# A change to a kernel

A Trainium2 kernel in raw Bass. Each change is traced through the code before it is run; then its result is given, and at the end why.

## The inputs

From the reference program:

~~~python
kernel_name = 'mk_dlrm_tower_d1_rec_r8_9e22c7'
~~~

The reference program's inputs, by name, type and shape:

~~~text
dense_ctx: float32 [2048, 16]
ids: int32 [2048, 40]
tbl_0: float32 [1250, 32]
tbl_1: float32 [1250, 32]
tbl_2: float32 [12500, 32]
tbl_3: float32 [1250, 32]
tbl_4: float32 [1250, 32]
tbl_5: float32 [12500, 32]
tbl_6: float32 [1000, 32]
tbl_7: float32 [12500, 32]
tbl_8: float32 [1250, 32]
tbl_9: float32 [12500, 32]
tbl_10: float32 [1250, 32]
tbl_11: float32 [125000, 32]
tbl_12: float32 [12500, 32]
tbl_13: float32 [125000, 32]
tbl_14: float32 [1250, 32]
tbl_15: float32 [12500, 32]
tbl_16: float32 [125000, 32]
tbl_17: float32 [125000, 32]
tbl_18: float32 [12500, 32]
tbl_19: float32 [125000, 32]
tbl_20: float32 [1250, 32]
tbl_21: float32 [1250, 32]
tbl_22: float32 [12500, 32]
tbl_23: float32 [1000, 32]
tbl_24: float32 [12500, 32]
tbl_25: float32 [125000, 32]
tbl_26: float32 [1000, 32]
tbl_27: float32 [12500, 32]
tbl_28: float32 [1250, 32]
tbl_29: float32 [12500, 32]
tbl_30: float32 [1000, 32]
tbl_31: float32 [1250, 32]
tbl_32: float32 [1000, 32]
tbl_33: float32 [12500, 32]
tbl_34: float32 [1000, 32]
tbl_35: float32 [1000, 32]
tbl_36: float32 [1250, 32]
tbl_37: float32 [12500, 32]
tbl_38: float32 [1250, 32]
tbl_39: float32 [1000, 32]
W_top1: float32 [796, 512]
b_top1: float32 [512]
W_top2: float32 [512, 256]
b_top2: float32 [256]
W_top3: float32 [256, 1]
L0_rec_W: float32 [780, 32, 32]
~~~

## The kernel

This version passes the check below.

~~~python
from contextlib import ExitStack
import concourse.bass as bass
from concourse import mybir
F32 = mybir.dt.float32
F32R = mybir.dt.float32r
I32 = mybir.dt.int32
ALU = mybir.AluOpType
ACT = mybir.ActivationFunctionType
P = 128
BATCH, FIELDS, EMB = 2048, 40, 32
DENSE = 16
H1, H2 = 512, 256
TILES = BATCH // P
CHUNK = 2 * P
CHUNKS = BATCH // CHUNK
O1, O2 = H1 // P, H2 // P
BLOCK, SMALL = 16, 8
HOT = (6, 23, 26, 30)
HOTS = len(HOT)
ORDER = [f for f in range(FIELDS) if f not in HOT] + list(HOT)
GATHERED = FIELDS - HOTS
GROUP = 8
GROUPS = 5
A1, A2, B1, B2, S1 = range(GROUPS)
GROUP_SIZE = [GROUP, GROUP, GROUP, GROUP, SMALL - HOTS]
RAWS, ETS = 6, 3
QUARTER = 4
V_A, V_B, V_S, V_ROW = 0, 24, 48, 60
VOCAB, PART = 1000, 125
PARTS = VOCAB // PART
PAIRS = HOTS // 2
HOT_RING = 3
SLOTS = 25
PIECES, A_BANKS = 2 * SLOTS, 3
CLASSES = 7
CLASS_OF = [s // 4 for s in range(24)] + [6]
CLASS_END = [3, 7, 11, 15, 19, 23, 24]
ROWS = [120, 128, 120, 128, 128, 128, 112]
BUF_OF = [0, 1, 0, 1, 0, 1, 2]
OWN, CROSS = (0, 2), (1, 3, 4, 5)
HALVED = (1, 4)
HALF = EMB // 2
Z_BANKS = 2
def sources_of_slot(s):
    k, at = CLASS_OF[s], s % 4
    if k in OWN:
        base = 0 if k == 0 else BLOCK
        n = 8 if at < 2 else 7
        return [(base + 4 * at + u, 256 * u, [base + (4 * at + u + 1 + i) % BLOCK for i in range(n)]) for u in range(4)]
    if k in CROSS:
        first = {1: BLOCK, 3: BLOCK + GROUP, 4: 2 * BLOCK, 5: 2 * BLOCK}[k] + 2 * at
        base = BLOCK if k == 5 else 0
        return [(first + u, 512 * u, [base + i for i in range(BLOCK)]) for u in range(2)]
    out = []
    for j in range(SMALL):
        n = 4 if j < 4 else 3
        out.append((2 * BLOCK + j, 128 * j if j < 4 else 512 + 96 * (j - 4),
                    [2 * BLOCK + (j + 1 + i) % SMALL for i in range(n)]))
    return out
def k_base(s):
    k, at = CLASS_OF[s], s % 4
    if k in OWN and at > 1:
        return 64 + 28 * (at - 2)
    return 0 if k == 6 else 32 * at
SOURCES = [sources_of_slot(s) for s in range(SLOTS)]
W_WIDTH = [sum(EMB * len(x[2]) for x in SOURCES[s]) for s in range(SLOTS)]
W_AT = [sum(W_WIDTH[:s]) for s in range(SLOTS + 1)]
assert len({frozenset((j, i)) for x in SOURCES for j, _, met in x for i in met}) == FIELDS * (FIELDS - 1) // 2
assert W_AT[SLOTS] == FIELDS * (FIELDS - 1) // 2 * EMB
HI_AT = [-9, -7, -2, 2, 8]
T_AT = [-8, -6, -1, 3, 9]
COPY_AT = [-7, -5, 0, 4, 10]
V_AT = [-5, -4, -1, 3, 11]
V_LAST = [4, 4, 5, 5, 6]
ET_FROM = [0, 2, 4, 10, 16]
ET_LAST = [9 - SLOTS, 15 - SLOTS, 24 - SLOTS, 1, 3]
HOT_AT = [[-23 + 3 * k for k in range(PARTS)], [1 + 2 * k for k in range(PARTS)]]
HOT_COPY_AT = [0, 16]
HOT_FIRST = [[9 * p + k for k in range(PARTS)] for p in range(PAIRS)]
HOT_FIRST_COPY_AT = [8, 17]
HOT_FROM = [18, 19]
HOT_V_AT = 18
HOT_V_COPY_AT = [19, SLOTS + 1]
SUM_AT = [[end + 2 + i for i in range(4)] for end in CLASS_END[:6]] + [[29]]
Z_COPY_AT = [9, 13, 17, 21, 25, 29, 30]
R_AT = [[16, 17], [18, 19], [20, 21], [22, 23], [26, 27], [30, 31], [32, 33]]
R_FIRST = [[26, 26], [27, 27], [28, 28], [29, 29], [30, 30], [31, 31], [32, 33]]
R_RELU_AT = 34
T2_AT = [35, 36]
T2_RELU_AT = 37
T3_AT, Y_AT = 38, 39
DENSE_AT = 12
W_AHEAD = 14
STAGE = 6
FIRST = -W_AHEAD - 2
END = TILES * SLOTS
LAST = END + Y_AT - SLOTS + 1
def groups_at(n, at):
    return [(t, g) for g in range(GROUPS) for t in [(n - at[g]) // SLOTS]
            if (n - at[g]) % SLOTS == 0 and 0 <= t < TILES]
def tile_at(n, at):
    t, rest = divmod(n - at, SLOTS)
    return t if rest == 0 and 0 <= t < TILES else None
def hot_at(n):
    out = []
    for p in range(PAIRS):
        for k in range(PARTS):
            c, rest = divmod(n - HOT_AT[p][k], 2 * SLOTS)
            if rest == 0 and 0 < c < CHUNKS:
                out.append((c, p, k))
            if n == HOT_FIRST[p][k]:
                out.append((0, p, k))
    return out
def hot_copies_at(n):
    out = [(0, p) for p in range(PAIRS) if n == HOT_FIRST_COPY_AT[p]]
    for p in range(PAIRS):
        c, rest = divmod(n - HOT_COPY_AT[p], 2 * SLOTS)
        if rest == 0 and 0 < c < CHUNKS:
            out.append((c, p))
    return out
def chunk_at(n, at):
    c, rest = divmod(n - at, 2 * SLOTS)
    return c if rest == 0 and 0 <= c < CHUNKS else None
def sums_at(n):
    out = []
    for k in range(CLASSES):
        count = 8 if k == 6 else HALF if k in HALVED else EMB
        for i, at in enumerate(SUM_AT[k]):
            if (t := tile_at(n, at)) is not None:
                out.append((t, k, range(count * i // len(SUM_AT[k]), count * (i + 1) // len(SUM_AT[k])), count))
    return out
def rows_gathered(q):
    return 16 * sum(GROUP_SIZE[r % GROUPS] for r in range(q % RAWS, q + 1, RAWS))
HELD_BEFORE = [4 - CLASSES, 5 - CLASSES, 0, 1, 2, 3, 6 - CLASSES]
def build(nc, ids, ids_hot, tables, w, dense, w1, b1, w2, b2, w3, ident, pick, rows, out):
    with ExitStack() as ctx:
        def sb(name, shape, dt=F32):
            return ctx.enter_context(nc.sbuf_tensor(name, shape, dt))
        def psum(name, shape):
            return ctx.enter_context(nc.psum_tensor(name, shape, F32))
        def sem(name):
            return ctx.enter_context(nc.semaphore(name))
        w_sb = sb("w_sb", [P, W_AT[SLOTS]])
        ids_sb = sb("ids_sb", [P, 2, QUARTER, GATHERED], I32)
        raw = sb("raw", [P, RAWS, GROUP, EMB])
        hl = sb("hl", [P, GROUP, 2, EMB])
        et = sb("et", [P, ETS, GROUP, P])
        et_hot = sb("et_hot", [P, HOTS, CHUNK])
        vt = sb("vt", [P, EMB, V_ROW])
        prod = sb("prod", [P, 2, EMB, P])
        prod_s = sb("prod_s", [P, EMB, 28])
        zt = sb("zt", [P, CLASSES, P])
        w1_sb = sb("w1_sb", [P, CLASSES, H1])
        w2_sb = sb("w2_sb", [P, O1, H2])
        w3_sb = sb("w3_sb", [P, O2])
        b1_sb = sb("b1_sb", [P, O1])
        b2_sb = sb("b2_sb", [P, O2])
        h1_sb = sb("h1_sb", [P, O1, P])
        h2_sb = sb("h2_sb", [P, O2, P])
        y_sb = sb("y_sb", [1, P])
        id_sb = sb("id_sb", [P, P])
        pick_sb = sb("pick_sb", [P, EMB])
        table = sb("table", [P, HOTS, PARTS, 2, EMB])
        hot_ids = sb("hot_ids", [P, 2, CHUNK], I32)
        rows_sb = sb("rows_sb", [P, PARTS])
        hot = sb("hot", [P, HOT_RING, 2, CHUNK])
        w1_flat = w1_sb[:].rearrange("p k o -> p (k o)")
        stage = [w1_flat[64 * (i % 2):64 * (i % 2) + 64, 1024 * (i // 2):1024 * (i // 2) + 1024] for i in range(STAGE)]
        table_in = prod[0:PART, 1].rearrange("p e k -> p (e k)")[:, 0:HOTS * PARTS * EMB] \
            .rearrange("p (f k e) -> p f k e", f=HOTS, k=PARTS)
        pick_in = prod[:, 1, EMB - 1, 0:EMB]
        a_ps = psum("a_ps", [P, A_BANKS, 512])
        z_ps = psum("z_ps", [P, Z_BANKS, 512])
        t_ps = psum("t_ps", [P, GROUP // 2, P])
        o_ps = psum("o_ps", [P, 2, CHUNK])
        h_ps = psum("h_ps", [P, O1, P])
        const_in = sem("const_in")
        ids_in = [sem(f"ids_in{i}") for i in range(2)]
        tables_in = sem("tables_in")
        top_in = sem("top_in")
        w_in = [sem(f"w_in{i}") for i in range(STAGE)]
        w_high = sem("w_high")
        w_low = sem("w_low")
        pick_ready = sem("pick_ready")
        table_high = sem("table_high")
        table_low = sem("table_low")
        gathered = [sem(f"gathered{i}") for i in range(RAWS)]
        h_split = sem("h_split")
        l_split = sem("l_split")
        e_transposed = sem("e_transposed")
        e_copied = sem("e_copied")
        et_in = [sem(f"et_in{i}") for i in range(ETS)]
        v_ready = sem("v_ready")
        hot_ids_in = sem("hot_ids_in")
        hot_distance = sem("hot_distance")
        hot_ready = sem("hot_ready")
        hot_read = sem("hot_read")
        hot_copied = sem("hot_copied")
        hot_in = [sem(f"hot_in{p}") for p in range(PAIRS)]
        hot_v_done = sem("hot_v_done")
        hot_v_ready = sem("hot_v_ready")
        a_ready = sem("a_ready")
        a_free = [sem(f"a_free{i}") for i in range(A_BANKS)]
        half_ready = sem("half_ready")
        z_summed = sem("z_summed")
        z_copied = sem("z_copied")
        z_read = sem("z_read")
        dense_in = sem("dense_in")
        h1_ready = sem("h1_ready")
        top2_done = sem("top2_done")
        h2_ready = sem("h2_ready")
        top3_done = sem("top3_done")
        y_ready = sem("y_ready")
        y_out = sem("y_out")
        def products(t, k):
            x = PIECES * t + 2 * CLASS_END[k] + 1
            return a_free[x % A_BANKS], x // A_BANKS + 1
        block = ctx.enter_context(nc.Block())
        @block.sync
        def _(sp):
            def weights_of(s):
                if s >= STAGE:
                    sp.wait_ge(w_low, s - STAGE + 1)
                for r in range(2):
                    sp.dma_start(stage[s % STAGE][EMB * r:EMB * r + EMB, 0:W_WIDTH[s]],
                                 w[:, W_AT[s]:W_AT[s + 1]]).then_inc(w_in[s % STAGE], 16)
            def ids_of(h):
                if h >= 2:
                    sp.wait_ge(v_ready, GROUPS * QUARTER * (h - 1))
                sp.dma_start(ids_sb[:, h % 2], ids[:, QUARTER * h:QUARTER * h + QUARTER]).then_inc(ids_in[h % 2], 16)
            def hot_ids_of(c, p):
                if 2 * c + p:
                    sp.wait_ge(hot_distance, PARTS * (2 * c + p))
                sp.dma_start(hot_ids[0:PART], ids_hot[2 * p:2 * p + 2, CHUNK * c:CHUNK * c + CHUNK]
                             .unsqueeze(0).broadcast_to([PART, 2, CHUNK])).then_inc(hot_ids_in, 16)
            def sources_of(t, g):
                q, size = GROUPS * t + g, GROUP_SIZE[g]
                n = q % ETS
                sp.wait_ge(e_copied, q + 1)
                sp.dma_start(et[64:128, n, 0:size:2, :], et[0:64, n, 0:size:2, :]).then_inc(et_in[n], 16)
                sp.dma_start(et[0:64, n, 1:size:2, :], et[64:128, n, 1:size:2, :]).then_inc(et_in[n], 16)
            def tables_of():
                for i in range(HOTS):
                    sp.dma_start(table_in[:, i], tables[GATHERED + i].rearrange("(p k) e -> p k e", p=PART)) \
                        .then_inc(tables_in, 16)
            def top_of():
                sp.wait_ge(w_low, SLOTS)
                sp.dma_start(w1_sb[:], w1).then_inc(top_in, 16)
                sp.dma_start(w2_sb[:], w2).then_inc(top_in, 16)
                sp.dma_start(b1_sb[:], b1).then_inc(top_in, 16)
                sp.dma_start(b2_sb[:], b2).then_inc(top_in, 16)
                sp.dma_start(w3_sb[:], w3).then_inc(top_in, 16)
            def hot_sources_of(c, p):
                sp.wait_ge(hot_copied, 2 * c + p + 1)
                sp.dma_start(et_hot[64:128, 2 * p:2 * p + 2, :], et_hot[0:64, 2 * p:2 * p + 2, :]).then_inc(hot_in[p], 16)
            def dense_of(t):
                if t:
                    sp.wait_ge(z_read, CLASSES * t)
                sp.dma_start(zt[112:128, CLASSES - 1, :], dense[:, P * t:P * t + P]).then_inc(dense_in, 16)
            def result_of(t):
                sp.wait_ge(y_ready, t + 1)
                sp.dma_start(out[:, P * t:P * t + P], y_sb[:]).then_inc(y_out, 16)
            ids_of(0)
            for s in range(STAGE - 2):
                weights_of(s)
            for n in range(FIRST, LAST):
                if STAGE - 2 <= n - FIRST + STAGE - 2 < SLOTS:
                    weights_of(n - FIRST + STAGE - 2)
                if n == FIRST + 2:
                    hot_ids_of(0, 0)
                    tables_of()
                if n == FIRST + 4:
                    ids_of(1)
                if n == SLOTS - W_AHEAD + 1:
                    top_of()
                for c, p, k in hot_at(n + 2):
                    if k == PARTS - 1 and 2 * c + p + 1 < 2 * CHUNKS:
                        hot_ids_of(c + p, 1 - p)
                for t, g in groups_at(n, COPY_AT):
                    sources_of(t, g)
                for c, p in hot_copies_at(n):
                    hot_sources_of(c, p)
                if (t := tile_at(n, DENSE_AT)) is not None:
                    dense_of(t)
                if (t := tile_at(n, Y_AT)) is not None:
                    result_of(t)
                if (t := tile_at(n, SLOTS - 1)) is not None and t % QUARTER == 0 and 0 < t < TILES - QUARTER:
                    ids_of(t // QUARTER + 1)
            sp.wait_ge(y_out, 16 * TILES)
        @block.gpsimd
        def _(pool):
            for t in range(TILES):
                if t % QUARTER == 0:
                    pool.wait_ge(ids_in[t // QUARTER % 2], 16 * (t // QUARTER // 2 + 1))
                for g in range(GROUPS):
                    q = GROUPS * t + g
                    if q >= RAWS:
                        pool.wait_ge(l_split, q - RAWS + 1)
                        pool.wait_ge(v_ready, q - RAWS + 1)
                    for i in range(GROUP_SIZE[g]):
                        f = GROUP * g + i
                        pool.indirect_dma_start(
                            out=raw[:, q % RAWS, i, :], out_offset=None, in_=tables[f],
                            in_offset=bass.IndirectOffsetOnAxis(
                                ap=ids_sb[:, t // QUARTER % 2, t % QUARTER, f:f + 1], axis=0),
                        ).then_inc(gathered[q % RAWS], 16)
        @block.tensor
        def _(pe):
            mm = nc.tensor.matmul
            def sources(t, g):
                q = GROUPS * t + g
                pe.wait_ge(l_split, q + 1)
                if q:
                    pe.wait_ge(e_copied, q)
                for u in range(GROUP_SIZE[g] // 2):
                    pair = hl[:, 2 * u:2 * u + 2].rearrange("p f s e -> p (f s e)")
                    last = nc.tensor.transpose(t_ps[:, u, :], pair, id_sb[:])
                last.then_inc(e_transposed, 1)
            def hot_sources(c, p, k):
                unit = PARTS * (2 * c + p) + k
                if unit == 0:
                    pe.wait_ge(table_low, 1)
                if k == 0 and p:
                    pe.wait_ge(hot_copied, 2 * c + 1)
                elif k == 0 and c:
                    pe.wait_ge(hot_v_ready, 2 * c)
                pe.wait_ge(hot_ready, unit + 1)
                for i in range(2):
                    of = table[0:PART, 2 * p + i, k].rearrange("p s e -> p (s e)")
                    last = mm(o_ps[0:64, i, :], of.bitcast(F32R),
                              hot[0:PART, unit % HOT_RING, i, :].bitcast(F32R),
                              start=k == 0 and i == 0, stop=k == PARTS - 1, skip_group_check=True)
                last.then_inc(hot_read, 1)
            def hot_values(c):
                for p in range(PAIRS):
                    pe.wait_ge(hot_in[p], 16 * (c + 1))
                for h in range(2):
                    for i in range(HOTS):
                        last = mm(o_ps[:, 0, P * h + EMB * i:P * h + EMB * i + EMB],
                                  et_hot[:, i, P * h:P * h + P].bitcast(F32R), pick_sb[:].bitcast(F32R),
                                  start=h == 0 and i == 0, stop=True, skip_group_check=True)
                last.then_inc(hot_v_done, 1)
            def a_of(x):
                (t, piece), bank = divmod(x, PIECES), x % A_BANKS
                s, half = divmod(piece, 2)
                if x >= A_BANKS:
                    pe.wait_ge(a_free[bank], x // A_BANKS)
                if t == 0 and half == 0:
                    pe.wait_ge(w_low, s + 1)
                if half == 0:
                    for g in range(GROUPS):
                        if ET_FROM[g] == s:
                            q = GROUPS * t + g
                            pe.wait_ge(et_in[q % ETS], 32 * (q // ETS + 1))
                    for p in range(PAIRS):
                        if HOT_FROM[p] == s and t % 2 == 0:
                            pe.wait_ge(hot_in[p], 16 * (t // 2 + 1))
                halved = CLASS_OF[s] in HALVED
                at = W_AT[s] + (512 * half if halved else 0)
                for j, column, met in SOURCES[s]:
                    width = EMB * len(met)
                    if halved:
                        column, width = 512 * half + column // 2, width // 2
                    if column // 512 == half:
                        if j < GATHERED:
                            of = et[:, (GROUPS * t + j // GROUP) % ETS, j % GROUP, :]
                        else:
                            of = et_hot[:, j - GATHERED, P * (t % 2):P * (t % 2) + P]
                        last = mm(a_ps[:, bank, column % 512:column % 512 + width], of.bitcast(F32R),
                                  w_sb[:, at:at + width].bitcast(F32R), start=True, stop=True, skip_group_check=True)
                    at += width
                last.then_inc(a_ready, 1)
            def sums_of(t, k, places, count):
                c, rows = CLASSES * t + k, ROWS[k]
                if places[0] == 0:
                    pe.wait_ge(*products(t, k))
                    if c >= Z_BANKS:
                        pe.wait_ge(z_copied, c - Z_BANKS + 1)
                for e in places:
                    if k == CLASSES - 1:
                        of = prod_s[:].rearrange("p e k -> p (e k)")[:, rows * e:rows * e + rows]
                    else:
                        of = prod[:, BUF_OF[k], e, 0:rows]
                    last = mm(z_ps[0:rows, c % Z_BANKS, 0:P], of, id_sb[:], is_transpose=True,
                              start=e == 0, stop=e == count - 1, skip_group_check=True)
                if places[-1] == count - 1:
                    last.then_inc(z_summed, 1)
            def top1(t, k, half):
                if half == 0:
                    pe.wait_ge(z_copied, CLASSES * t + k + 1)
                    if k == 0:
                        if t:
                            pe.wait_ge(y_ready, t)
                        else:
                            pe.wait_ge(top_in, 16 * 5)
                    if k == CLASSES - 1:
                        pe.wait_ge(dense_in, 16 * (t + 1))
                rows = P if k == CLASSES - 1 else ROWS[k]
                for o in (2 * half, 2 * half + 1):
                    last = mm(h_ps[:, o, :], w1_sb[0:rows, k, P * o:P * o + P], zt[0:rows, k, :],
                              start=k == 0 and o == 0, stop=k == CLASSES - 1, skip_group_check=True)
                if half:
                    last.then_inc(z_read, 1)
            def top2(t, half):
                if half == 0:
                    pe.wait_ge(h1_ready, t + 1)
                for k in (2 * half, 2 * half + 1):
                    for o in range(O2):
                        last = mm(h_ps[:, o, :], w2_sb[:, k, P * o:P * o + P], h1_sb[:, k, :],
                                  start=k == 0 and o == 0, stop=k == O1 - 1, skip_group_check=True)
                if half:
                    last.then_inc(top2_done, 1)
            def top3(t):
                pe.wait_ge(h2_ready, t + 1)
                for k in range(O2):
                    last = mm(h_ps[0:1, 0, :], w3_sb[:, k:k + 1], h2_sb[:, k, :], start=k == 0, stop=k == O2 - 1)
                last.then_inc(top3_done, 1)
            pe.wait_ge(const_in, 16 * 3)
            pe.wait_ge(pick_ready, 1)
            for n in range(FIRST, LAST):
                if 0 <= n < END:
                    a_of(2 * n)
                for t, k, places, count in sums_at(n):
                    sums_of(t, k, places, count)
                for t, g in groups_at(n, T_AT):
                    sources(t, g)
                if 0 <= n < END:
                    a_of(2 * n + 1)
                for c, p, k in hot_at(n):
                    hot_sources(c, p, k)
                if (c := chunk_at(n, HOT_V_AT)) is not None:
                    hot_values(c)
                for k in range(CLASSES):
                    for half in range(2):
                        t = 0 if n == R_FIRST[k][half] else tile_at(n, R_AT[k][half]) or None
                        if t is not None:
                            top1(t, k, half)
                for half in range(2):
                    if (t := tile_at(n, T2_AT[half])) is not None:
                        top2(t, half)
                if (t := tile_at(n, T3_AT)) is not None:
                    top3(t)
        @block.scalar
        def _(act):
            copy = nc.scalar.activation
            def weights_high(s):
                half = 64 * (s % 2)
                act.wait_ge(w_in[s % STAGE], 32 * (s // STAGE + 1))
                copy(w_sb[half:half + 64, W_AT[s]:W_AT[s + 1]].bitcast(F32R), stage[s % STAGE][:, 0:W_WIDTH[s]],
                     ACT.Copy).then_inc(w_high, 1)
            def split_high(t, g):
                q, size = GROUPS * t + g, GROUP_SIZE[g]
                act.wait_ge(gathered[q % RAWS], rows_gathered(q))
                if q:
                    act.wait_ge(e_transposed, q)
                copy(hl[:, 0:size, 0, :].bitcast(F32R), raw[:, q % RAWS, 0:size, :], ACT.Copy).then_inc(h_split, 1)
            def copy_sources(t, g):
                q, half = GROUPS * t + g, GROUP_SIZE[g] // 2
                n = q % ETS
                act.wait_ge(e_transposed, q + 1)
                if SLOTS * t + ET_LAST[g] >= 0:
                    act.wait_ge(a_ready, 2 * (SLOTS * t + ET_LAST[g] + 1))
                copy(et[0:64, n, 0:2 * half:2, :].bitcast(F32R), t_ps[0:64, 0:half], ACT.Copy)
                copy(et[64:128, n, 1:2 * half:2, :].bitcast(F32R), t_ps[64:128, 0:half], ACT.Copy).then_inc(e_copied, 1)
            def met_fields(t, g):
                q, size = GROUPS * t + g, GROUP_SIZE[g]
                act.wait_ge(gathered[q % RAWS], rows_gathered(q))
                if t:
                    act.wait_ge(*products(t - 1, V_LAST[g]))
                of = raw[:, q % RAWS, 0:size, :].rearrange("p f e -> p e f")
                at = [V_A, V_A + GROUP, V_B, V_B + GROUP, V_S][g]
                last = copy(vt[:, :, at:at + size], of, ACT.Copy)
                if g in (A1, B1):
                    last = copy(vt[:, :, at + BLOCK:at + BLOCK + GROUP], of, ACT.Copy)
                if g == S1:
                    last = copy(vt[:, :, at + SMALL:at + SMALL + 3], of[:, :, 0:3], ACT.Copy)
                last.then_inc(v_ready, 1)
            def hot_distances(c, p, k):
                unit = PARTS * (2 * c + p) + k
                act.wait_ge(hot_ids_in, 16 * (2 * c + p + 1))
                if unit == 0:
                    act.wait_ge(const_in, 16 * 3)
                if unit >= HOT_RING:
                    act.wait_ge(hot_read, unit - HOT_RING + 1)
                copy(hot[0:PART, unit % HOT_RING].bitcast(F32R), hot_ids[0:PART], ACT.Abs,
                     bias=rows_sb[0:PART, k:k + 1]).then_inc(hot_distance, 1)
            def hot_rows(c, p, k):
                unit = PARTS * (2 * c + p) + k
                act.wait_ge(hot_distance, unit + 1)
                of = hot[0:PART, unit % HOT_RING]
                copy(of.bitcast(F32R), of, ACT.Relu, bias=1.0, scale=-1.0).then_inc(hot_ready, 1)
            def copy_hot(c, p):
                act.wait_ge(hot_read, PARTS * (2 * c + p + 1))
                if c:
                    act.wait_ge(a_ready, PIECES * 2 * c)
                copy(et_hot[0:64, 2 * p:2 * p + 2, :].bitcast(F32R), o_ps[0:64], ACT.Copy).then_inc(hot_copied, 1)
            def hot_met(t):
                act.wait_ge(hot_v_done, t // 2 + 1)
                if t:
                    act.wait_ge(*products(t - 1, CLASSES - 1))
                of = o_ps[:, 0, P * (t % 2):P * (t % 2) + P].rearrange("p (f e) -> p e f", f=HOTS)
                copy(vt[:, :, V_S + SMALL - HOTS:V_S + SMALL], of, ACT.Copy).then_inc(hot_v_ready, 1)
            def copy_sums(t, k):
                c, rows = CLASSES * t + k, ROWS[k]
                act.wait_ge(z_summed, c + 1)
                if t:
                    act.wait_ge(z_read, c - CLASSES + 1)
                copy(zt[0:rows, k, :], z_ps[0:rows, c % Z_BANKS, 0:P], ACT.Copy).then_inc(z_copied, 1)
            def relu1(t):
                act.wait_ge(z_read, CLASSES * (t + 1))
                for o in range(O1):
                    last = copy(h1_sb[:, o, :], h_ps[:, o, :], ACT.Relu, bias=b1_sb[:, o:o + 1])
                last.then_inc(h1_ready, 1)
            def relu2(t):
                act.wait_ge(top2_done, t + 1)
                for o in range(O2):
                    last = copy(h2_sb[:, o, :], h_ps[:, o, :], ACT.Relu, bias=b2_sb[:, o:o + 1])
                last.then_inc(h2_ready, 1)
            def result(t):
                act.wait_ge(top3_done, t + 1)
                if t:
                    act.wait_ge(y_out, 16 * t)
                copy(y_sb[:], h_ps[0:1, 0, :], ACT.Copy).then_inc(y_ready, 1)
            act.dma_start(id_sb[:], ident).then_inc(const_in, 16)
            act.dma_start(rows_sb[0:PART], rows).then_inc(const_in, 16)
            act.dma_start(pick_in, pick).then_inc(const_in, 16)
            for n in range(FIRST, LAST):
                if 0 <= n + W_AHEAD < SLOTS:
                    weights_high(n + W_AHEAD)
                if n == -4:
                    act.wait_ge(tables_in, 16 * HOTS)
                    copy(table[0:PART, :, :, 0, :].bitcast(F32R), table_in, ACT.Copy).then_inc(table_high, 1)
                for c, p, k in hot_at(n + 1):
                    hot_rows(c, p, k)
                for t, g in groups_at(n, HI_AT):
                    split_high(t, g)
                for t, g in groups_at(n, COPY_AT):
                    copy_sources(t, g)
                for c, p in hot_copies_at(n):
                    copy_hot(c, p)
                for k in range(CLASSES):
                    if (t := tile_at(n, Z_COPY_AT[k])) is not None:
                        copy_sums(t, k)
                for t, g in groups_at(n, V_AT):
                    met_fields(t, g)
                for h in range(2):
                    if (c := chunk_at(n, HOT_V_COPY_AT[h])) is not None:
                        hot_met(2 * c + h)
                if (t := tile_at(n, R_RELU_AT)) is not None:
                    relu1(t)
                if (t := tile_at(n, T2_RELU_AT)) is not None:
                    relu2(t)
                if (t := tile_at(n, Y_AT)) is not None:
                    result(t)
                for c, p, k in hot_at(n + 2):
                    hot_distances(c, p, k)
        @block.vector
        def _(dve):
            tt = nc.vector.tensor_tensor
            def weights_low(s):
                dve.wait_ge(w_high, s + 1)
                half = 64 * (s % 2)
                high = w_sb[half:half + 64, W_AT[s]:W_AT[s + 1]]
                low = w_sb[64 - half:128 - half, W_AT[s]:W_AT[s + 1]]
                tt(low.bitcast(F32R), stage[s % STAGE][:, 0:W_WIDTH[s]], high, ALU.subtract).then_inc(w_low, 1)
            def split_low(t, g):
                q, size = GROUPS * t + g, GROUP_SIZE[g]
                dve.wait_ge(h_split, q + 1)
                tt(hl[:, 0:size, 1, :].bitcast(F32R), raw[:, q % RAWS, 0:size, :], hl[:, 0:size, 0, :],
                   ALU.subtract).then_inc(l_split, 1)
            def windows(place, count, width):
                of = vt[:, :, place:place + width]
                step, offset = of.ap[0], of.offset
                return bass.AP(of.tensor, offset, [list(step), [1, count], [V_ROW, EMB], [1, width]])
            def multiply(x):
                t, piece = divmod(x, PIECES)
                s, half = divmod(piece, 2)
                k, at, column = CLASS_OF[s], s % 4, k_base(s)
                dve.wait_ge(a_ready, x + 1)
                if half == 0:
                    if s == 0 or k != CLASS_OF[s - 1]:
                        held = CLASSES * t + HELD_BEFORE[k] + 1
                        if held > 0:
                            dve.wait_ge(z_summed, held)
                    for g, first in ((A2, 0), (B2, 8), (S1, 24)):
                        if s == first:
                            dve.wait_ge(v_ready, GROUPS * t + g + 1)
                    if k == CLASSES - 1:
                        dve.wait_ge(hot_v_ready, t + 1)
                a = a_ps[:, x % A_BANKS]
                if k in HALVED:
                    place, column = V_B if k == 5 else V_A, column
                    a = a.rearrange("p (j e i) -> p j e i", j=2, e=HALF)
                    of = vt[:, HALF * half:HALF * half + HALF, place:place + BLOCK]
                    of = of.unsqueeze(1).broadcast_to([P, 2, HALF, BLOCK])
                    if half == 0:
                        to = prod[:, BUF_OF[k], 0:HALF, column:column + 2 * BLOCK].rearrange("p e (j i) -> p j e i", j=2)
                        tt(to, a, of, ALU.mult).then_inc(a_free[x % A_BANKS], 1)
                    else:
                        tt(a, a, of, ALU.mult).then_inc(half_ready, 1)
                    return
                if k in CROSS:
                    place, column = V_B if k == 5 else V_A, column + BLOCK * half
                    last = tt(prod[:, BUF_OF[k], :, column:column + BLOCK], a.rearrange("p (e i) -> p e i", e=EMB),
                              vt[:, :, place:place + BLOCK], ALU.mult)
                else:
                    if k in OWN:
                        count, width = 2, 8 if at < 2 else 7
                        place = (V_A if k == 0 else V_B) + 4 * at + 2 * half + 1
                        to = prod[:, BUF_OF[k], :, column + 2 * width * half:column + 2 * width * (half + 1)]
                        of = a.rearrange("p (j x) -> p j x", j=2)[:, :, 0:EMB * width]
                    else:
                        count, width, place = 4, 4 - half, V_S + 4 * half + 1
                        to = prod_s[:, :, 16 * half:16 * half + 4 * width]
                        of = a[:, 0:4 * EMB * width].rearrange("p (j x) -> p j x", j=4)
                    last = tt(to.rearrange("p e (j i) -> p j e i", j=count), of.rearrange("p j (e i) -> p j e i", e=EMB),
                              windows(place, count, width), ALU.mult)
                last.then_inc(a_free[x % A_BANKS], 1)
            def add_halves(n):
                t, s = divmod(n, SLOTS)
                k, column, bank = CLASS_OF[s], k_base(s), (2 * n + 1) % A_BANKS
                done = sum(CLASS_OF[r] in HALVED for r in range(s))
                dve.wait_ge(half_ready, 4 * len(HALVED) * t + done + 1)
                of = prod[:, BUF_OF[k], 0:HALF, column:column + 2 * BLOCK].rearrange("p e (j i) -> p j e i", j=2)
                tt(of, a_ps[:, bank].rearrange("p (j e i) -> p j e i", j=2, e=HALF), of, ALU.add).then_inc(a_free[bank], 1)
            dve.wait_ge(const_in, 16 * 3)
            nc.vector.tensor_copy(pick_sb[:].bitcast(F32R), pick_in).then_inc(pick_ready, 1)
            for n in range(FIRST, LAST):
                if 0 <= n + W_AHEAD < SLOTS:
                    weights_low(n + W_AHEAD)
                if n == -4:
                    dve.wait_ge(table_high, 1)
                    tt(table[0:PART, :, :, 1, :].bitcast(F32R), table_in, table[0:PART, :, :, 0, :],
                       ALU.subtract).then_inc(table_low, 1)
                late = 0 < n <= END and CLASS_OF[(n - 1) % SLOTS] in HALVED
                if 0 <= n < END:
                    multiply(2 * n)
                if late:
                    add_halves(n - 1)
                if 0 <= n < END:
                    multiply(2 * n + 1)
                for t, g in groups_at(n, HI_AT):
                    split_low(t, g)
def kernel(**inputs):
    import numpy as np
    import concourse.bacc as bacc
    from concourse.bass_utils import run_bass_kernel_spmd
    nc = bacc.Bacc("TRN2", target_bir_lowering=False, num_devices=1)
    arrays = {}
    def given(name, a):
        arrays[name] = np.ascontiguousarray(a)
        return nc.dram_tensor(name, a.shape, mybir.dt.from_np(a.dtype), kind="ExternalInput").ap()
    i_of, j_of = np.triu_indices(FIELDS, k=1)
    pair = -np.ones((FIELDS, FIELDS), np.int64)
    pair[i_of, j_of] = np.arange(len(i_of))
    ids_in = np.asarray(inputs["ids"])
    ids = ids_in[:, ORDER[:GATHERED]].reshape(TILES, P, GATHERED).transpose(1, 0, 2)
    w_in = np.asarray(inputs["L0_rec_W"])
    w = np.zeros((EMB, W_AT[SLOTS]), w_in.dtype)
    w1_in = np.asarray(inputs["W_top1"])
    w1 = np.zeros((P, CLASSES, H1), w1_in.dtype)
    for s in range(SLOTS):
        at, row = W_AT[s], k_base(s)
        for j, _, met in SOURCES[s]:
            block = w[:, at:at + EMB * len(met)].reshape(EMB, EMB, len(met))
            for n, i in enumerate(met):
                source, other = ORDER[j], ORDER[i]
                k = pair[min(source, other), max(source, other)]
                block[:, :, n] = w_in[k] if source < other else w_in[k].T
                if CLASS_OF[s] < CLASSES - 1:
                    w1[row + n, CLASS_OF[s]] = w1_in[k]
                else:
                    w1[row + n:112:28, -1] = w1_in[k]
            w[:, at:at + EMB * len(met)] = block.reshape(EMB, -1)
            at, row = at + EMB * len(met), row + len(met)
        if CLASS_OF[s] in HALVED:
            both = w[:, W_AT[s]:W_AT[s + 1]].reshape(EMB, 2, 2, HALF * BLOCK)
            w[:, W_AT[s]:W_AT[s + 1]] = both.transpose(0, 2, 1, 3).reshape(EMB, -1)
    w1[112:128, -1] = w1_in[len(i_of):]
    pick = np.zeros((P, EMB), np.float32)
    pick[0:EMB] = pick[EMB:2 * EMB] = np.eye(EMB)
    args = [
        given("ids_d", ids),
        given("ids_hot_d", ids_in[:, ORDER[GATHERED:]].T),
        [given(f"tbl_{f}_d", np.asarray(inputs[f"tbl_{f}"])) for f in ORDER],
        given("w_d", w),
        given("dense_d", np.asarray(inputs["dense_ctx"]).T),
        given("w_top1_d", w1),
        given("b_top1_d", np.asarray(inputs["b_top1"]).reshape(O1, P).T),
        given("w_top2_d", np.asarray(inputs["W_top2"]).reshape(O1, P, H2).transpose(1, 0, 2)),
        given("b_top2_d", np.asarray(inputs["b_top2"]).reshape(O2, P).T),
        given("w_top3_d", np.asarray(inputs["W_top3"]).reshape(O2, P).T),
        given("ident_d", np.eye(P, dtype=np.float32)),
        given("pick_d", pick),
        given("rows_d", -(np.arange(PART)[:, None] * PARTS + np.arange(PARTS)[None, :]).astype(np.float32)),
    ]
    y = nc.dram_tensor("y_d", (1, BATCH), F32, kind="ExternalOutput").ap()
    build(nc, *args, y)
    r = run_bass_kernel_spmd(nc, [arrays], core_ids=[0])
    return r.results[0]["y_d"].reshape(BATCH, 1)
~~~

## The check

Each version is built for the chip and then run in the instruction-level simulator with its race detector on. The run must end, and the outputs must be finite and agree with the reference within bounds. A version can fail by a data race, a semaphore race, a deadlock, NaN or inf, wrong values, a read of memory that it has not written, or a refusal by the build. The simulator fills memory that was never written with NaN and refuses most reads of bytes that still belong to an earlier tile. The race detector takes semaphore waits and drains, with what follows from them, as order. Queue order serves between TensorE's matmuls and transposes, except in the row-tile case below; on another engine it does not order a compute instruction's write after an earlier compute instruction's read, whatever the distance. It also counts as data races, when nothing orders them, two engines on one PSUM bank and 32-partition quadrant, reads included; two matmuls from different row tiles of one tiling mode into one bank and quadrant; and two Pool instructions in which different Q7 cores both read or both write the same 16 partitions, the cores being counted from each operand's start partition. A wait on an engine's compute instruction covers its earlier compute instructions. Most reads of SBUF or PSUM bytes last written under another tensor's name are refused, padding included.

## Change 1, to the kernel above

~~~diff
--- before.py
+++ after.py
@@ -15,7 +15,7 @@
 CHUNKS = BATCH // CHUNK
 O1, O2 = H1 // P, H2 // P
 BLOCK, SMALL = 16, 8
-HOT = (6, 23, 26, 30)
+HOT = (6, 23, 26, 30, 32, 34)
 HOTS = len(HOT)
 ORDER = [f for f in range(FIELDS) if f not in HOT] + list(HOT)
 GATHERED = FIELDS - HOTS
@@ -30,6 +30,7 @@
 PARTS = VOCAB // PART
 PAIRS = HOTS // 2
 HOT_RING = 3
+HOT_ETS = PAIRS + 1
 SLOTS = 25
 PIECES, A_BANKS = 2 * SLOTS, 3
 CLASSES = 7
@@ -38,7 +39,7 @@
 ROWS = [120, 128, 120, 128, 128, 128, 112]
 BUF_OF = [0, 1, 0, 1, 0, 1, 2]
 OWN, CROSS = (0, 2), (1, 3, 4, 5)
-HALVED = (1, 4)
+HALVED = (1, 3, 5)
 HALF = EMB // 2
 Z_BANKS = 2
 def sources_of_slot(s):
@@ -74,13 +75,13 @@
 V_LAST = [4, 4, 5, 5, 6]
 ET_FROM = [0, 2, 4, 10, 16]
 ET_LAST = [9 - SLOTS, 15 - SLOTS, 24 - SLOTS, 1, 3]
-HOT_AT = [[-23 + 3 * k for k in range(PARTS)], [1 + 2 * k for k in range(PARTS)]]
-HOT_COPY_AT = [0, 16]
-HOT_FIRST = [[9 * p + k for k in range(PARTS)] for p in range(PAIRS)]
-HOT_FIRST_COPY_AT = [8, 17]
-HOT_FROM = [18, 19]
-HOT_V_AT = 18
-HOT_V_COPY_AT = [19, SLOTS + 1]
+HOT_AT = [[at + min(2 * k, 13) for k in range(PARTS)] for at in (-32, -17, 1)]
+HOT_COPY_AT = [-18, 0, 16]
+HOT_FIRST = [[at + k for k in range(PARTS)] for at in (-6, 2, 10)]
+HOT_FIRST_COPY_AT = [2, 10, 18]
+TABLE_AT = -8
+HOT_FROM = [17, 18, 19]
+HOT_V_AT, HOT_V_COPY_AT = 21, 22
 SUM_AT = [[end + 2 + i for i in range(4)] for end in CLASS_END[:6]] + [[29]]
 Z_COPY_AT = [9, 13, 17, 21, 25, 29, 30]
 R_AT = [[16, 17], [18, 19], [20, 21], [22, 23], [26, 27], [30, 31], [32, 33]]
@@ -118,9 +119,6 @@
         if rest == 0 and 0 < c < CHUNKS:
             out.append((c, p))
     return out
-def chunk_at(n, at):
-    c, rest = divmod(n - at, 2 * SLOTS)
-    return c if rest == 0 and 0 <= c < CHUNKS else None
 def sums_at(n):
     out = []
     for k in range(CLASSES):
@@ -145,9 +143,9 @@
         raw = sb("raw", [P, RAWS, GROUP, EMB])
         hl = sb("hl", [P, GROUP, 2, EMB])
         et = sb("et", [P, ETS, GROUP, P])
-        et_hot = sb("et_hot", [P, HOTS, CHUNK])
+        et_hot = sb("et_hot", [P, HOT_ETS, 2, CHUNK])
         vt = sb("vt", [P, EMB, V_ROW])
-        prod = sb("prod", [P, 2, EMB, P])
+        prod = [sb("prod0", [P, EMB, P]), sb("prod1", [P, HALF, P])]
         prod_s = sb("prod_s", [P, EMB, 28])
         zt = sb("zt", [P, CLASSES, P])
         w1_sb = sb("w1_sb", [P, CLASSES, H1])
@@ -166,9 +164,9 @@
         hot = sb("hot", [P, HOT_RING, 2, CHUNK])
         w1_flat = w1_sb[:].rearrange("p k o -> p (k o)")
         stage = [w1_flat[64 * (i % 2):64 * (i % 2) + 64, 1024 * (i // 2):1024 * (i // 2) + 1024] for i in range(STAGE)]
-        table_in = prod[0:PART, 1].rearrange("p e k -> p (e k)")[:, 0:HOTS * PARTS * EMB] \
+        table_in = prod[1][0:PART].rearrange("p e k -> p (e k)")[:, 0:HOTS * PARTS * EMB] \
             .rearrange("p (f k e) -> p f k e", f=HOTS, k=PARTS)
-        pick_in = prod[:, 1, EMB - 1, 0:EMB]
+        pick_in = prod[1][:, HALF - 1, 0:EMB]
         a_ps = psum("a_ps", [P, A_BANKS, 512])
         z_ps = psum("z_ps", [P, Z_BANKS, 512])
         t_ps = psum("t_ps", [P, GROUP // 2, P])
@@ -196,7 +194,7 @@
         hot_ready = sem("hot_ready")
         hot_read = sem("hot_read")
         hot_copied = sem("hot_copied")
-        hot_in = [sem(f"hot_in{p}") for p in range(PAIRS)]
+        hot_in = [sem(f"hot_in{i}") for i in range(HOT_ETS)]
         hot_v_done = sem("hot_v_done")
         hot_v_ready = sem("hot_v_ready")
         a_ready = sem("a_ready")
@@ -229,8 +227,8 @@
                     sp.wait_ge(v_ready, GROUPS * QUARTER * (h - 1))
                 sp.dma_start(ids_sb[:, h % 2], ids[:, QUARTER * h:QUARTER * h + QUARTER]).then_inc(ids_in[h % 2], 16)
             def hot_ids_of(c, p):
-                if 2 * c + p:
-                    sp.wait_ge(hot_distance, PARTS * (2 * c + p))
+                if PAIRS * c + p:
+                    sp.wait_ge(hot_distance, PARTS * (PAIRS * c + p))
                 sp.dma_start(hot_ids[0:PART], ids_hot[2 * p:2 * p + 2, CHUNK * c:CHUNK * c + CHUNK]
                              .unsqueeze(0).broadcast_to([PART, 2, CHUNK])).then_inc(hot_ids_in, 16)
             def sources_of(t, g):
@@ -251,8 +249,10 @@
                 sp.dma_start(b2_sb[:], b2).then_inc(top_in, 16)
                 sp.dma_start(w3_sb[:], w3).then_inc(top_in, 16)
             def hot_sources_of(c, p):
-                sp.wait_ge(hot_copied, 2 * c + p + 1)
-                sp.dma_start(et_hot[64:128, 2 * p:2 * p + 2, :], et_hot[0:64, 2 * p:2 * p + 2, :]).then_inc(hot_in[p], 16)
+                pair = PAIRS * c + p
+                n = pair % HOT_ETS
+                sp.wait_ge(hot_copied, pair + 1)
+                sp.dma_start(et_hot[64:128, n], et_hot[0:64, n]).then_inc(hot_in[n], 16)
             def dense_of(t):
                 if t:
                     sp.wait_ge(z_read, CLASSES * t)
@@ -274,8 +274,8 @@
                 if n == SLOTS - W_AHEAD + 1:
                     top_of()
                 for c, p, k in hot_at(n + 2):
-                    if k == PARTS - 1 and 2 * c + p + 1 < 2 * CHUNKS:
-                        hot_ids_of(c + p, 1 - p)
+                    if k == PARTS - 1 and PAIRS * c + p + 1 < PAIRS * CHUNKS:
+                        hot_ids_of(*divmod(PAIRS * c + p + 1, PAIRS))
                 for t, g in groups_at(n, COPY_AT):
                     sources_of(t, g)
                 for c, p in hot_copies_at(n):
@@ -312,18 +312,18 @@
                 pe.wait_ge(l_split, q + 1)
                 if q:
                     pe.wait_ge(e_copied, q)
+                if g == B1 and t:
+                    pe.wait_ge(hot_v_ready, t)
                 for u in range(GROUP_SIZE[g] // 2):
                     pair = hl[:, 2 * u:2 * u + 2].rearrange("p f s e -> p (f s e)")
                     last = nc.tensor.transpose(t_ps[:, u, :], pair, id_sb[:])
                 last.then_inc(e_transposed, 1)
             def hot_sources(c, p, k):
-                unit = PARTS * (2 * c + p) + k
+                unit = PARTS * (PAIRS * c + p) + k
                 if unit == 0:
                     pe.wait_ge(table_low, 1)
-                if k == 0 and p:
-                    pe.wait_ge(hot_copied, 2 * c + 1)
-                elif k == 0 and c:
-                    pe.wait_ge(hot_v_ready, 2 * c)
+                elif k == 0:
+                    pe.wait_ge(hot_copied, PAIRS * c + p)
                 pe.wait_ge(hot_ready, unit + 1)
                 for i in range(2):
                     of = table[0:PART, 2 * p + i, k].rearrange("p s e -> p (s e)")
@@ -331,15 +331,15 @@
                               hot[0:PART, unit % HOT_RING, i, :].bitcast(F32R),
                               start=k == 0 and i == 0, stop=k == PARTS - 1, skip_group_check=True)
                 last.then_inc(hot_read, 1)
-            def hot_values(c):
-                for p in range(PAIRS):
-                    pe.wait_ge(hot_in[p], 16 * (c + 1))
-                for h in range(2):
-                    for i in range(HOTS):
-                        last = mm(o_ps[:, 0, P * h + EMB * i:P * h + EMB * i + EMB],
-                                  et_hot[:, i, P * h:P * h + P].bitcast(F32R), pick_sb[:].bitcast(F32R),
-                                  start=h == 0 and i == 0, stop=True, skip_group_check=True)
+            def hot_values(t):
+                pe.wait_ge(e_copied, min(GROUPS * (t + 1) + 2, GROUPS * TILES))
+                for i in range(HOTS):
+                    last = mm(t_ps[:, 0:2, :].rearrange("p u x -> p (u x)")[:, EMB * i:EMB * i + EMB],
+                              hot_of(t, i), pick_sb[:].bitcast(F32R), start=i == 0, stop=True, skip_group_check=True)
                 last.then_inc(hot_v_done, 1)
+            def hot_of(t, i):
+                pair = PAIRS * (t // 2) + i // 2
+                return et_hot[:, pair % HOT_ETS, i % 2, P * (t % 2):P * (t % 2) + P].bitcast(F32R)
             def a_of(x):
                 (t, piece), bank = divmod(x, PIECES), x % A_BANKS
                 s, half = divmod(piece, 2)
@@ -354,7 +354,8 @@
                             pe.wait_ge(et_in[q % ETS], 32 * (q // ETS + 1))
                     for p in range(PAIRS):
                         if HOT_FROM[p] == s and t % 2 == 0:
-                            pe.wait_ge(hot_in[p], 16 * (t // 2 + 1))
+                            pair = PAIRS * (t // 2) + p
+                            pe.wait_ge(hot_in[pair % HOT_ETS], 16 * (pair // HOT_ETS + 1))
                 halved = CLASS_OF[s] in HALVED
                 at = W_AT[s] + (512 * half if halved else 0)
                 for j, column, met in SOURCES[s]:
@@ -363,10 +364,10 @@
                         column, width = 512 * half + column // 2, width // 2
                     if column // 512 == half:
                         if j < GATHERED:
-                            of = et[:, (GROUPS * t + j // GROUP) % ETS, j % GROUP, :]
+                            of = et[:, (GROUPS * t + j // GROUP) % ETS, j % GROUP, :].bitcast(F32R)
                         else:
-                            of = et_hot[:, j - GATHERED, P * (t % 2):P * (t % 2) + P]
-                        last = mm(a_ps[:, bank, column % 512:column % 512 + width], of.bitcast(F32R),
+                            of = hot_of(t, j - GATHERED)
+                        last = mm(a_ps[:, bank, column % 512:column % 512 + width], of,
                                   w_sb[:, at:at + width].bitcast(F32R), start=True, stop=True, skip_group_check=True)
                     at += width
                 last.then_inc(a_ready, 1)
@@ -380,7 +381,7 @@
                     if k == CLASSES - 1:
                         of = prod_s[:].rearrange("p e k -> p (e k)")[:, rows * e:rows * e + rows]
                     else:
-                        of = prod[:, BUF_OF[k], e, 0:rows]
+                        of = prod[BUF_OF[k]][:, e, 0:rows]
                     last = mm(z_ps[0:rows, c % Z_BANKS, 0:P], of, id_sb[:], is_transpose=True,
                               start=e == 0, stop=e == count - 1, skip_group_check=True)
                 if places[-1] == count - 1:
@@ -428,8 +429,8 @@
                     a_of(2 * n + 1)
                 for c, p, k in hot_at(n):
                     hot_sources(c, p, k)
-                if (c := chunk_at(n, HOT_V_AT)) is not None:
-                    hot_values(c)
+                if (t := tile_at(n, HOT_V_AT)) is not None:
+                    hot_values(t)
                 for k in range(CLASSES):
                     for half in range(2):
                         t = 0 if n == R_FIRST[k][half] else tile_at(n, R_AT[k][half]) or None
@@ -473,11 +474,11 @@
                 if g in (A1, B1):
                     last = copy(vt[:, :, at + BLOCK:at + BLOCK + GROUP], of, ACT.Copy)
                 if g == S1:
-                    last = copy(vt[:, :, at + SMALL:at + SMALL + 3], of[:, :, 0:3], ACT.Copy)
+                    last = copy(vt[:, :, at + SMALL:at + SMALL + size], of, ACT.Copy)
                 last.then_inc(v_ready, 1)
             def hot_distances(c, p, k):
-                unit = PARTS * (2 * c + p) + k
-                act.wait_ge(hot_ids_in, 16 * (2 * c + p + 1))
+                unit = PARTS * (PAIRS * c + p) + k
+                act.wait_ge(hot_ids_in, 16 * (PAIRS * c + p + 1))
                 if unit == 0:
                     act.wait_ge(const_in, 16 * 3)
                 if unit >= HOT_RING:
@@ -485,21 +486,25 @@
                 copy(hot[0:PART, unit % HOT_RING].bitcast(F32R), hot_ids[0:PART], ACT.Abs,
                      bias=rows_sb[0:PART, k:k + 1]).then_inc(hot_distance, 1)
             def hot_rows(c, p, k):
-                unit = PARTS * (2 * c + p) + k
+                unit = PARTS * (PAIRS * c + p) + k
                 act.wait_ge(hot_distance, unit + 1)
                 of = hot[0:PART, unit % HOT_RING]
                 copy(of.bitcast(F32R), of, ACT.Relu, bias=1.0, scale=-1.0).then_inc(hot_ready, 1)
             def copy_hot(c, p):
-                act.wait_ge(hot_read, PARTS * (2 * c + p + 1))
-                if c:
-                    act.wait_ge(a_ready, PIECES * 2 * c)
-                copy(et_hot[0:64, 2 * p:2 * p + 2, :].bitcast(F32R), o_ps[0:64], ACT.Copy).then_inc(hot_copied, 1)
+                pair = PAIRS * c + p
+                act.wait_ge(hot_read, PARTS * (pair + 1))
+                if pair >= HOT_ETS:
+                    act.wait_ge(a_ready, PIECES * 2 * ((pair - HOT_ETS) // PAIRS + 1))
+                    act.wait_ge(hot_v_done, 2 * ((pair - HOT_ETS) // PAIRS + 1))
+                copy(et_hot[0:64, pair % HOT_ETS].bitcast(F32R), o_ps[0:64], ACT.Copy).then_inc(hot_copied, 1)
             def hot_met(t):
-                act.wait_ge(hot_v_done, t // 2 + 1)
+                act.wait_ge(hot_v_done, t + 1)
                 if t:
                     act.wait_ge(*products(t - 1, CLASSES - 1))
-                of = o_ps[:, 0, P * (t % 2):P * (t % 2) + P].rearrange("p (f e) -> p e f", f=HOTS)
-                copy(vt[:, :, V_S + SMALL - HOTS:V_S + SMALL], of, ACT.Copy).then_inc(hot_v_ready, 1)
+                of = t_ps[:, 0:2, :].rearrange("p u x -> p (u x)")[:, 0:EMB * HOTS].rearrange("p (f e) -> p e f", f=HOTS)
+                at = V_S + SMALL - HOTS
+                copy(vt[:, :, at:at + HOTS], of, ACT.Copy)
+                copy(vt[:, :, at + SMALL:at + SMALL + 1], of[:, :, 0:1], ACT.Copy).then_inc(hot_v_ready, 1)
             def copy_sums(t, k):
                 c, rows = CLASSES * t + k, ROWS[k]
                 act.wait_ge(z_summed, c + 1)
@@ -527,7 +532,7 @@
             for n in range(FIRST, LAST):
                 if 0 <= n + W_AHEAD < SLOTS:
                     weights_high(n + W_AHEAD)
-                if n == -4:
+                if n == TABLE_AT:
                     act.wait_ge(tables_in, 16 * HOTS)
                     copy(table[0:PART, :, :, 0, :].bitcast(F32R), table_in, ACT.Copy).then_inc(table_high, 1)
                 for c, p, k in hot_at(n + 1):
@@ -543,9 +548,8 @@
                         copy_sums(t, k)
                 for t, g in groups_at(n, V_AT):
                     met_fields(t, g)
-                for h in range(2):
-                    if (c := chunk_at(n, HOT_V_COPY_AT[h])) is not None:
-                        hot_met(2 * c + h)
+                if (t := tile_at(n, HOT_V_COPY_AT)) is not None:
+                    hot_met(t)
                 if (t := tile_at(n, R_RELU_AT)) is not None:
                     relu1(t)
                 if (t := tile_at(n, T2_RELU_AT)) is not None:
@@ -594,20 +598,20 @@
                     of = vt[:, HALF * half:HALF * half + HALF, place:place + BLOCK]
                     of = of.unsqueeze(1).broadcast_to([P, 2, HALF, BLOCK])
                     if half == 0:
-                        to = prod[:, BUF_OF[k], 0:HALF, column:column + 2 * BLOCK].rearrange("p e (j i) -> p j e i", j=2)
+                        to = prod[BUF_OF[k]][:, 0:HALF, column:column + 2 * BLOCK].rearrange("p e (j i) -> p j e i", j=2)
                         tt(to, a, of, ALU.mult).then_inc(a_free[x % A_BANKS], 1)
                     else:
                         tt(a, a, of, ALU.mult).then_inc(half_ready, 1)
                     return
                 if k in CROSS:
                     place, column = V_B if k == 5 else V_A, column + BLOCK * half
-                    last = tt(prod[:, BUF_OF[k], :, column:column + BLOCK], a.rearrange("p (e i) -> p e i", e=EMB),
+                    last = tt(prod[BUF_OF[k]][:, :, column:column + BLOCK], a.rearrange("p (e i) -> p e i", e=EMB),
                               vt[:, :, place:place + BLOCK], ALU.mult)
                 else:
                     if k in OWN:
                         count, width = 2, 8 if at < 2 else 7
                         place = (V_A if k == 0 else V_B) + 4 * at + 2 * half + 1
-                        to = prod[:, BUF_OF[k], :, column + 2 * width * half:column + 2 * width * (half + 1)]
+                        to = prod[BUF_OF[k]][:, :, column + 2 * width * half:column + 2 * width * (half + 1)]
                         of = a.rearrange("p (j x) -> p j x", j=2)[:, :, 0:EMB * width]
                     else:
                         count, width, place = 4, 4 - half, V_S + 4 * half + 1
@@ -621,14 +625,14 @@
                 k, column, bank = CLASS_OF[s], k_base(s), (2 * n + 1) % A_BANKS
                 done = sum(CLASS_OF[r] in HALVED for r in range(s))
                 dve.wait_ge(half_ready, 4 * len(HALVED) * t + done + 1)
-                of = prod[:, BUF_OF[k], 0:HALF, column:column + 2 * BLOCK].rearrange("p e (j i) -> p j e i", j=2)
+                of = prod[BUF_OF[k]][:, 0:HALF, column:column + 2 * BLOCK].rearrange("p e (j i) -> p j e i", j=2)
                 tt(of, a_ps[:, bank].rearrange("p (j e i) -> p j e i", j=2, e=HALF), of, ALU.add).then_inc(a_free[bank], 1)
             dve.wait_ge(const_in, 16 * 3)
             nc.vector.tensor_copy(pick_sb[:].bitcast(F32R), pick_in).then_inc(pick_ready, 1)
             for n in range(FIRST, LAST):
                 if 0 <= n + W_AHEAD < SLOTS:
                     weights_low(n + W_AHEAD)
-                if n == -4:
+                if n == TABLE_AT:
                     dve.wait_ge(table_high, 1)
                     tt(table[0:PART, :, :, 1, :].bitcast(F32R), table_in, table[0:PART, :, :, 0, :],
                        ALU.subtract).then_inc(table_low, 1)
~~~

### Trace

**1. Hunks.**
- `HOT` grows to 6: `HOTS`=6, `GATHERED`=34, `PAIRS`=3, `GROUP_SIZE[S1]`=2; `table` grows.
- `HOT_ETS`=4.
- `HALVED`=(1,3,5).
- New `HOT_AT`, `HOT_COPY_AT`, `HOT_FIRST`, `TABLE_AT`, `HOT_FROM`, `HOT_V_AT`, `HOT_V_COPY_AT`.
- `chunk_at` removed.
- `et_hot` becomes a ring [P,4,2,256]; `prod` splits into `prod0`, `prod1`.
- `table_in`, `pick_in` move to `prod1`.
- `hot_in`: four semaphores.
- Sync: `hot_ids_of`, `hot_sources_of` and their caller use `PAIRS*c+p`.
- Tensor: `sources` gains a `hot_v_ready` wait; `hot_sources` waits on `hot_copied`; `hot_values` runs per tile into `t_ps`; `hot_of`; `a_of`; `sums_of`.
- Scalar: `met_fields`, `hot_distances`, `hot_rows`, `copy_hot`, `hot_met` (reads `t_ps`), loop.
- Vector: `TABLE_AT`, `prod` indexing.

**2. SBUF, bytes per partition.** `w_sb` 99840, `ids_sb` 1088, `raw` 6144, `hl` 2048, `et` 12288, `et_hot` 8192, `vt` 7680, `prod0` 16384, `prod1` 8192, `prod_s` 3584, `zt` 3584, `w1_sb` 14336, `w2_sb` 4096, `w3`/`b1`/`b2` 32, `h1` 2048, `h2` 1024, `y_sb` 512, `id_sb` 512, `pick_sb` 128, `table` 12288, `hot_ids` 2048, `rows_sb` 32, `hot` 6144: total 212224. The Trainium skill, "SBUF — State Buffer", gives about 208 KiB usable, 212992. The old sum is 212224 + 192 (`ids_sb`) + 8192 (`prod`) − 4096 (`et_hot`) − 4096 (`table`) = 212416. The new layout is smaller. PSUM tensors are unchanged: 3+2+1+1+1 = 8 banks.

**3. `prod1`.** `BUF_OF`=1 for classes 1, 3, 5, all halved, so `e` stays below 16; class 4 uses `prod0` with 32. `table_in` takes 6·8·32 = 1536 of 2048 elements, `pick_in` elements 1920..1951: disjoint. First vector write is class 1 at step 4, after the `table_low` subtraction in its own queue; it waits on `a_ready` 9, from `a_of(8)`, issued after `hot_sources` unit 0 (step −6) waited `table_low`. `a_of` also follows `pe.wait_ge(pick_ready, 1)`. `add_halves`: 12 `half_ready` increments per tile; slot 20 has `done`=8 and waits 12t+9. Class 1 `products` is x=15, incremented by `add_halves(7)`.

**4. Order of hot units.** Chunk 0: steps −6..1, 2..9, 10..17. Chunk 1: base 18, 33, 51 with offsets 0,2,…,12,13, so 18–31, 33–46, 51–64; chunk 2: 68–81, 83–96, 101–114; chunk 7 ends at 364 < `END` 400. Units rise with the step. Copies: 2, 10, 18, 32, 50, 66, 82, 100, 116, each after its pair's last unit and no later than the next pair's first.

**5. Deadlock at the start?** Scalar `hot_distances` unit u stands at step n−2, `hot_rows` at n−1. Unit 0's distance is at the end of step −8 and waits `hot_ids_in` 16, issued by sync at `FIRST+2` = −14 with the tables. Sync at step −1 waits `hot_distance` 8, produced by scalar at the end of step −1. Scalar before that needs `w_in` up to slot 13; sync issues `weights_of(n+20)`, already done. Distance u waits `hot_read` u−2, a tensor unit from one step earlier than the scalar step. Pair 1 begins at tensor step 2 and waits `hot_copied` 1; scalar step 2 runs `hot_rows` for step 3 (distance issued in step 1, waiting on unit 6), then `copy_hot(0,0)`, waiting `hot_read` 8 from tensor step 1. `split_high` ahead of it waits only on its `gathered` count and on earlier transposes. No cycle forms. Step 18 has the same shape: `copy_hot(0,2)`, then unit 24. `a_of` at slot 17 waits pair 0 (sync step 2), slot 18 pair 1, slot 19 pair 2 (sync step 18).

**6. Are hot sources waited for before first use?** Sources j=32,33 (group 4, indices 0,1) are read at slot 16 after `et_in`. Slot 17 reads j=34,35 (pair 0), slot 18 pair 1, slot 19 pair 2, matching `HOT_FROM`. `hot_values(t)` at step 21 lost its `hot_in` waits but is issued after those `a_of` waits of the even tile.

**7. Ring reuse.** Pair 4 (step 50) overwrites slot 0 and waits `a_ready` 100: `a_of(99)` at step 49 is the last read by tile 1, and `hot_v_done` 2 comes from step 46. Pair 3 (step 32) takes the fresh slot 3. Pair 5 at 66 and pair 6 at 82 wait for the same counts; pair 7 at step 100 waits `a_ready` 200 (step 99) and `hot_v_done` 4 (step 96). The SBUF DMA follows `hot_copied`, so it inherits these. Each `hot_in[n]` has one DMA per round, and the next round follows `a_ready` counts issued after the tensor wait on the earlier value. `hot_ids_in`: each DMA waits for all distances of the previous pair, which stood behind the previous wait.

**8. `o_ps`.** The removed `hot_v_ready` wait guarded reads of `o_ps` by `hot_met`, which no longer exist. The only reader is `copy_hot`, and each pair's `start` matmul waits `hot_copied` ≥ pair. Both halves are written with one `start`, columns disjoint.

**9. `t_ps` shared with `hot_values`: a bank conflict?** It is one bank. The Trainium skill, "PSUM — Partial Sum Buffer", warns that two engines on one bank and quadrant collide. For tile t the tensor order is: A1 of t+1 at step 17, A2 at 19, `hot_values` at 21, B1 at 24. `hot_values` waits `e_copied` 5(t+1)+2, the copy of q=5(t+1)+1, made at scalar step 20. For t=15 the bound is 80, the copy of q=79 at step 385, before 396. `hot_met(t)` waits `hot_v_done` t+1. `sources(t+1, B1)` waits `hot_v_ready` t+1, incremented on the second copy of `hot_met(t)` (scalar step 22), which covers the first. Later transposes follow B1 in queue; `hot_met` at step 22 waits only on tensor step 21 and on `products(t-1, 6)`, long past. Written-bits: `start` on i=0 clears the bank, and i=1..5 write disjoint columns 32..191, overwriting. The fp32 transposes write pure results afterwards; their flags are inside the builder and are not printed.

**10. S1 of size 2.** `sources` transposes one pair; `copy_sources` uses `half`=1 with slices `0:2:2` and `1:2:2`; sync's two DMAs keep 32 per round. `rows_gathered` follows `GROUP_SIZE`. `hl[:, 0:2]` only is read.

**11. `vt` small block.** Windows for class 6: half 0 covers V_S+1..V_S+7; half 1 starts V_S+5, count 4, width 3, reaching V_S+10. Writers: `met_fields` columns 48,49 and 56,57 (fields 32,33 wrapped); `hot_met` 50..55 and 58 (field 34 wrapped). Index 58 < 60. The reader at slot 24 waits `v_ready` 5t+5 and `hot_v_ready` t+1; both writers wait `products(t-1, 6)`. No column is written twice.

**12. Weighing.** Space fits, unit order is monotone, no wait points forward in a cycle, and every new read has a writer. The riskiest new access is the matmul into `t_ps` in `hot_values`, closed before by `pe.wait_ge(e_copied, min(...))` and after by `pe.wait_ge(hot_v_ready, t)` in `sources`. The host packing follows `HALVED` and `ORDER`. The version is expected to pass.

Verdict before the run: it passes the check (chance of passing: 82 in 100).

### Result

The version passed the check. It also gave the right result on a Trainium2 chip.

## Why change 1 passed

A near version deadlocked:

~~~text
DeadlockException: Deadlock detected!
simulate(): machine quiescent with 17 timeline(s) still parked — deadlock:
  core 0 I-101: parked on SemWait { wait: SyncWait { sync_type: semaphore, id: 112, ant_name: Some("w_low"), wait_mode: sem_ge_imm, wait_value: Some(9), wait_reg: None }, receive_overhead_ns: 0 }
  core 0 I-11920: parked on SemWait { wait: SyncWait { sync_type: semaphore, id: 111, ant_name: Some("w_high"), wait_mode: sem_ge_imm, wait_value: Some(9), wait_reg: None }, receive_overhead_ns: 7 }
[cut]
~~~

From that version to this one:

~~~diff
--- before.py
+++ after.py
@@ -76,8 +76,9 @@
 ET_FROM = [0, 2, 4, 10, 16]
 ET_LAST = [9 - SLOTS, 15 - SLOTS, 24 - SLOTS, 1, 3]
-HOT_AT = [[at + 2 * k for k in range(PARTS)] for at in (-33, -17, 1)]
+HOT_AT = [[at + min(2 * k, 13) for k in range(PARTS)] for at in (-32, -17, 1)]
 HOT_COPY_AT = [-18, 0, 16]
-HOT_FIRST = [[at + k for k in range(PARTS)] for at in (-8, 1, 10)]
-HOT_FIRST_COPY_AT = [0, 9, 18]
+HOT_FIRST = [[at + k for k in range(PARTS)] for at in (-6, 2, 10)]
+HOT_FIRST_COPY_AT = [2, 10, 18]
+TABLE_AT = -8
 HOT_FROM = [17, 18, 19]
 HOT_V_AT, HOT_V_COPY_AT = 21, 22
@@ -532,5 +533,5 @@
                 if 0 <= n + W_AHEAD < SLOTS:
                     weights_high(n + W_AHEAD)
-                if n == -4:
+                if n == TABLE_AT:
                     act.wait_ge(tables_in, 16 * HOTS)
                     copy(table[0:PART, :, :, 0, :].bitcast(F32R), table_in, ACT.Copy).then_inc(table_high, 1)
@@ -632,5 +633,5 @@
                 if 0 <= n + W_AHEAD < SLOTS:
                     weights_low(n + W_AHEAD)
-                if n == -4:
+                if n == TABLE_AT:
                     dve.wait_ge(table_high, 1)
                     tt(table[0:PART, :, :, 1, :].bitcast(F32R), table_in, table[0:PART, :, :, 0, :],
~~~

The tightest place is the start of chunk 0. `hot_sources` unit 0 waits `table_low` 1. The vector queue raises that only after `table_high`, which comes from the scalar copy at `n == TABLE_AT`. The scalar queue itself blocks in `hot_distances` at unit 3 on `hot_read` 1, which is unit 0's matmul. The rule comes from the code: the table copy must stand ahead of that wait in the scalar queue. Here the copy is at step −8, and unit 3's distance is at step −5. `TABLE_AT` moves the vector subtraction as well, which is needed: left at step −4 it would stand behind `weights_low(10)`, which waits on a scalar copy issued after step −5.

In the near version `HOT_FIRST` began at −8, so unit 3's distance stood at the end of step −7, while the copy stayed at `n == -4`. Scalar waited on tensor, tensor on vector, and vector on scalar. The message fits this. Scalar had finished `weights_high(7)`, so `w_high` stopped at 8. I-11920 waits for `w_high` 9, likely `weights_low(8)`. I-101 waits for `w_low` 9, likely `weights_of(14)`. The scalar and tensor waits are cut from the message.

`TABLE_AT = -8` is the line that removes this block: starting at −6 with the copy still at −4 would block at step −5 (not run). In the kernel before the change, `n == -4` was safe because unit 3's distance stood at step 1.

The trace in hindsight. Steps 4, 5 and 9 carried the forecast, but the closest risk was missed. Step 5 says "No cycle forms" without placing `TABLE_AT` (−8) against the first `hot_read` wait (step −5). Step 3 names the `table_low` wait only as protection for `prod1`.

Step 2 is false at "+ 192 (`ids_sb`)" and "212416". The old `ids_sb` is 2·4·36·4 = 1152 bytes, 64 more than 1088, not 192. So the old sum is 212288. The new layout is still smaller, by 64 bytes. Both sums stay under the about 208 KiB that step 2 takes as the limit, so "Space fits" in step 12 holds.

Step 9 rested on transpose flags that are not printed; the right result on the chip settles that doubt for this run. The build settles that the new layout fits.

To carry over. When a change moves a ring's first units earlier in a hand-scheduled kernel, list the one-time waits of the first consumer (here `table_low`). Check that the instructions which satisfy them stand in each queue ahead of the first wait for a ring slot to free.
